# A change to a kernel

A Trainium2 kernel in raw Bass. Each change is traced through the code before it is run; then its result is given, and at the end why.

## The inputs

From the reference program:

~~~python
kernel_name = 'mk_conv_attn_hybrid_d2_conv_nchw256_r4_36733f'
~~~

The reference program's inputs, by name, type and shape:

~~~text
x: float32 [32, 64, 16, 16]
L0_conv_w1: float32 [576, 64]
L0_conv_b1: float32 [576]
L0_conv_w2: float32 [576, 64]
L0_conv_b2: float32 [576]
L0_conv_bias: float32 [64]
L1_attn_rotations: float32 [1, 64, 4, 4]
L1_attn_norm1_g: float32 [64]
L1_attn_norm1_b: float32 [64]
L1_attn_q_w: float32 [64, 64]
L1_attn_kv_w: float32 [64, 128]
L1_attn_norm2_g: float32 [64]
L1_attn_norm2_b: float32 [64]
L1_attn_fc1_w: float32 [64, 256]
L1_attn_fc1_b: float32 [256]
L1_attn_fc2_w: float32 [256, 64]
L1_attn_fc2_b: float32 [64]
L1_ffn_router_w: float32 [8, 64]
L1_ffn_w1: float32 [8, 682, 64]
L1_ffn_w2: float32 [8, 64, 682]
L1_ffn_w3: float32 [8, 682, 64]
~~~

## The kernel

This version passes the check below. Parts that the changes do not touch are left out, as marked.

~~~python
from contextlib import ExitStack
import concourse.bass as bass
from concourse import mybir
from concourse.bass import ds
P = 128
B, C, HH, WW = 32, 64, 16, 16
N = HH * WW
T = B * N
GB = 4
NG = B // GB
GT = GB * N
NJ = GT // P
HASHES, BUCKETS = 4, 8
M = HASHES * BUCKETS
HEADS = 8
DH = C // HEADS
DFF = 4 * C
NE = 8
HID = 682
CF = 5
CR = HID - CF * P
CH = CF + 1
# ... lines 23 to 29 stand in the diff
XS = 2048.0
EPS = 1e-5
TINY = 1e-30
EXP_MASK = 0x7F800000
SCALE_EXP = 127 + 13 + 127
BACK_EXP = 13 + 11
MASKED = -1e30
ALU = mybir.AluOpType
ACT = mybir.ActivationFunctionType
F32 = mybir.dt.float32
F16 = mybir.dt.float16
U32 = mybir.dt.uint32
I32 = mybir.dt.int32
AX = mybir.AxisListType
def hybrid_block(nc, x, conv_bias, rotations, norm1_g, norm1_b, q_w, kv_w, norm2_g, norm2_b,
                 fc1_w, fc1_b, fc2_w, fc2_b, router_w, w1, w2, w3, out):
    with ExitStack() as ctx:
        def sb(name, shape, dt=F32):
            return ctx.enter_context(nc.sbuf_tensor(name, shape, dt))
        def sem(name):
            return ctx.enter_context(nc.semaphore(name))
        rows = nc.dram_tensor("expert_rows", (NE * REG + MT, ROW), F32).ap()
        results = nc.dram_tensor("expert_results", (DUMP, C), F32).ap()
        ident = sb("ident", [P, P])
        ident16 = sb("ident16", [P, P], F16)
        pair_mean = sb("pair_mean", [P, P])
        before = sb("before", [P, P])
# ... lines 57 to 91 left out
        wn = sb("wn", [P, 2, CH, C])
        w2n = sb("w2n", [C, CH * P])
        w_hi = sb("w_hi", [P, 2, CH, C], F16)
        w_lo = sb("w_lo", [P, 2, CH, C], F16)
        w2_parts = sb("w2_parts", [C, 2, CH * P], F16)
        w13 = sb("w13", [P, NE, 2, CH, 2, P], F16)
        w2s = sb("w2s", [P, NE, CH, 2, C], F16)
# ... lines 99 to 149 left out
        silu = ssub[:, :, :, :].rearrange("p b h m -> p b (h m)")
        prob = sb("prob", [P, 2, 4, P])
        prob_t = sb("prob_t", [P, 2, 4, P])
# ... lines 153 to 159 left out
        hbuf = sb("hbuf", [P, 2, CH, MT])
        hparts = hbuf[:, :, :, :].rearrange("p b k n -> p b (k n)").bitcast(F16)\
            .rearrange("p b (k a n) -> p b k a n", k=CH, a=2)
# ... lines 163 to 186 left out
        posall = sb("posall", [P, NE, NJ])
        posk = sb("posk", [P, 2, NE, NJ])
        posf = sb("posf", [P, 2, NJ])
        pos = sb("pos", [P, 2, NJ], U32)
        srow = sb("srow", [P, 2, NJ, ROW])
        cnt8 = sb("cnt8", [P, NE])
        k_rows = sb("k_rows", [P, T // MT])
        over = beq[:, :, :].rearrange("p a k -> p (a k)").rearrange("p (e n) -> p e n", e=NE)
        tiles = sb("tiles", [P, NE])
        tiles_end = sb("tiles_end", [P, NE])
        adjust = sb("adjust", [P, NE])
        g_no = sb("g_no", [P, NS])
        g_row = sb("g_row", [P, NS])
        past = prob[:, :, :, :].rearrange("p b a n -> p (b a n)")[:, 0:NS * NE].rearrange("p (t e) -> p t e", e=NE)
        past_a = prob_t[:, :, :, :].rearrange("p b a n -> p (b a n)")[:, 0:NS * NE].rearrange("p (t e) -> p t e", e=NE)
        n_past = sb("n_past", [P, NS])
        a_past = sb("a_past", [P, NS])
        tile_expert = sb("tile_expert", [P, NS], U32)
        tile_expert_f = sb("tile_expert_f", [P, NS])
        e_no = sb("e_no", [P, NE])
        tile_back = sb("tile_back", [P, NS, 3])
        tile_row = sb("tile_row", [P, NS], U32)
        pad_row = sb("pad_row", [P, NE], U32)
        pad = sb("pad", [P, 2, ROW])
        xin = sb("xin", [P, 2, 2, ROW])
        xs = onehot[:, :, :].rearrange("p a k -> p (a k)").bitcast(F16).rearrange("p (b n) -> p b n", b=2)
# ... lines 213 to 219 stand in the diff
        bk0 = ps("bk0", [P, 512])
        bk12 = ps("bk12", [P, 2, 512])
        bk34 = ps("bk34", [P, 2, 512])
        bk56 = ps("bk56", [P, 2, 512])
        bk7 = ps("bk7", [P, 512])
        bk5, bk6 = bk56[:, 0, :], bk56[:, 1, :]
        t_ps = bk0[:, :]
        gmean_ps = bk0[:, 0:2]
        gvar_ps = bk0[:, 8:10]
        rot_ps = bk5[:, 0:256]
        pool_ps = bk5[:, 256:256 + C + 1]
        poolt_ps = bk5[0:C + 2, 384:512]
        av_ps = bk5[:, 0:4 * (C + HEADS)].rearrange("p (j c) -> p j c", j=4)
        k_ps = bk34[0:C + 1, 0, 0:P]
        v_ps = bk34[:, 0, 256:512].rearrange("p (b c) -> p b c", b=GB)
        fc1_ps = [bk7[:, :], bk6]
        y_ps = bk7[:, :].rearrange("p (j c) -> p j c", j=NJ)
        l_ps = bk12[:, 0, 0:NJ * NE].rearrange("p (j e) -> p j e", j=NJ)
        pos_ps = bk12[:, 1, 0:NE * NJ].rearrange("p (e j) -> p e j", e=NE)
        w13_q = w13[:, :, :, :, :, :].rearrange("p e t k a n -> p e (t k a) n")
        w_turn_ps = bk0[:, :].bitcast(F16)
        waited = sem("waited")
        small_loaded = sem("small_loaded")
        experts_loaded = sem("experts_loaded")
        w2_loaded = sem("w2_loaded")
# ... lines 245 to 250 left out
        h1_ready = sem("h1_ready")
        h3_ready = sem("h3_ready")
        silu_ready = sem("silu_ready")
        h_ready = sem("h_ready")
        h_hi_ready = sem("h_hi_ready")
        h_lo_dve = sem("h_lo_dve")
        h_lo_pool = sem("h_lo_pool")
        ylow_ready = sem("ylow_ready")
# ... lines 259 to 359 left out
        def write_pad(queue, row):
            queue.dma_start(rows[ds(row, MT), :].rearrange("(h p) w -> p h w", h=2), pad[:, :, :])\
# ... lines 362 to 364 left out
        def _(sp):
# ... lines 366 to 388 left out
            def iteration(a=None, b=None, c=None, d=None):
                if a is not None:
                    wait(sp, x_used, a)
                    sp.dma_start(flat, x_groups[ds(a, 1)].rearrange("g p s n -> (g p) s n")).then_inc(x_loaded, 16)
                if c is not None:
                    wait(sp, w_parts_ready, c)
                    for t, w in enumerate((w1, w3)):
                        we = w[ds(c, 1)].rearrange("e h c -> (e h) c")
# ... lines 397 to 399 left out
                    w2e = w2[ds(c, 1)].rearrange("e c h -> (e c) h")
# ... lines 401 to 408 left out
            def load(t, b):
                row = sp.value_load(tile_row[0:1, ds(t, 1)], min_val=0, max_val=NE * REG)
                sp.dma_start(xin[:, b, :, :], rows[ds(row, MT), :].rearrange("(h p) w -> p h w", h=2))\
# ... lines 412 to 414 left out
            with sp.Fori(0, (NT - 1) // 2) as k:
# ... lines 416 to 419 left out
            sp.wait_ge(y_scattered[0], 32 * ((NT + 1) // 2))
            sp.wait_ge(y_scattered[1], 32 * (NT // 2))
            res_v = results.rearrange("(k i j p) c -> i k p j c", k=2, i=NG, p=P)
            def load_results(i, b):
                for k in range(2):
                    sp.dma_start(res[:, b, k, :, :], res_v[ds(i, 1), k].rearrange("i p j c -> (i p) j c"))\
# ... lines 426 to 428 left out
            with sp.Fori(0, NG // 2 - 1) as k:
# ... lines 430 to 433 left out
        def _(pool):
# ... lines 435 to 500 left out
            g.memset(w2n[:, HID:CH * P], 0.0)
# ... lines 502 to 516 left out
            pool.sem_inc(waited, 1)
# ... lines 518 to 539 left out
            def residual(b):
                pool.wait_ge(att_read, 2 * b + 2)
                wait(pool, t2_ready, b)
# ... lines 543 to 545 left out
            def token_sum(b):
                pool.wait_ge(tok_ready, b + 1)
                wait(pool, x2t_ready, b)
# ... lines 549 to 553 left out
            def complete_rows(d):
                wait(pool, scattered, d * 2 * NJ * 16)
# ... lines 556 to 558 left out
                pool.sem_inc(waited, 1)
# ... lines 560 to 562 left out
            def scatter(d, tiles_):
                pool.wait_ge(rows_ready, d + 1)
                pool.wait_ge(pos_ready, d + 1)
                pool.sem_inc(waited, 1)
# ... lines 567 to 571 left out
            def largest_weight(c):
                pool.wait_ge(w_max_ready, c + 1)
                pool.sem_inc(waited, 1)
                g.partition_all_reduce(wmax_all[:, :], wmax[:, :], P, bass.bass_isa.ReduceOp.max)\
                    .then_inc(w_max_all, 1)
            def iteration(a=None, b=None, c=None, d=None):
                run(c, late_rstd, 1)
                run(a, group_rstd)
                run(d, complete_rows)
                run(b, token_sum)
                run(c, largest_weight)
                run(d, scatter, (0, 1, 2, 3))
                run(a, token_rstd)
                run(c, late_rstd, 2)
                run(d, scatter, (4, 5, 6, 7))
                run(b, residual)
            pipeline(pool, iteration)
            def take_route(nth, b, free=None):
                pool.wait_ge(xin_loaded[b], 16 * (nth + 1))
                if free is not None:
                    pool.wait_ge(yout_ready[b], free)
                pool.sem_inc(waited, 1)
                g.tensor_copy(route[:, b, :, :], xin[:, b, :, C:C + 2]).then_inc(route_ready, 1)
            def store(nth, b):
                pool.wait_ge(yout_ready[b], nth + 1)
                pool.sem_inc(waited, 1)
                for h in range(2):
                    g.indirect_dma_start(
                        results[:, :], bass.IndirectOffsetOnAxis(ap=dest[:, b, h:h + 1], axis=0),
# ... lines 601 to 622 stand in the diff
            mm = nc.tensor.matmul
            turn = nc.tensor.transpose
            pe.wait_ge(consts_ready, 2)
            mm(bk12[0:C + 1, 0, 0:C + M + 2 * C], diag_g1[:, :], proj[:, :], start=True, stop=True)
            for a in range(2):
                mm(bk12[:, 1, a:a + 1], fc1_n[0:C, a * P:(a + 1) * P], b2c[:, :], start=True, stop=True)
            turn(bk12[:, 1, 8:8 + NE], router_n[:, :], ident[0:NE, 0:NE]).then_inc(pe_setup, 1)
            pe.wait_ge(dve_setup, DVE_SETUP)
            def pair_means(a):
                wait(pe, n1t_ready, 2 * a)
                pe.wait_ge(mean_ready, a + 1)
                mm(gmean_ps, pair_mean[:, :], mv[:, :, 0], start=True, stop=True).then_inc(gmean_ready, 1)
            def pair_variances(a):
                pe.wait_ge(chvar_ready, a + 1)
                mm(gvar_ps, pair_mean[:, :], chvar[:, :], start=True, stop=True).then_inc(gvar_done, 1)
            def convolution(a, s):
                pe.wait_ge(conv_ready, a + 1)
                if True:
                    for f in range(2):
                        o = t_ps[:, (2 * s + f) * P:(2 * s + f + 1) * P]
                        h0 = f * HH // 2
                        mm(o, xres[:, s, h0:h0 + 8, :], ident[:, :], start=True, stop=False)
                        for dy in range(3):
                            last = mm(o, hsum[:, s, h0 + dy:h0 + dy + 8, :], ident[:, :], start=False, stop=dy == 2)
                if s == 1:
                    last.then_inc(t_ready, 1)
            def turn_n1(a):
                pe.wait_ge(n1_ready, a + 1)
                wait(pe, w_stored, 4 * (a - 1))
                for h in range(2):
                    if h == 1:
                        pe.wait_ge(n1t_ready, 2 * a + 1)
                    for j in range(4):
                        last = turn(bk0[0:C + 1, j * P:(j + 1) * P], n1[:, 4 * h + j, :], ident[:, :])
                    last.then_inc(n1_turned, 1)
            def rotate(b):
                pe.wait_ge(n1t_ready, 2 * b + 2)
                wait(pe, att_read, 2 * b)
                for j in range(NJ):
                    last = mm(rot_ps[:, j * M:(j + 1) * M], n1t[:, j * P:(j + 1) * P], rot_aug[:, :],
                              start=True, stop=True)
                last.then_inc(rot_ready, 1)
            def queries(b):
                wait(pe, probt_ready, 4 * b)
                for h in range(2):
                    last = mm(bk34[0:C + 1, h, :], q_aug[:, :], n1t[:, h * 512:(h + 1) * 512], start=True, stop=True)
                last.then_inc(q_ready, 1)
            def bucket_sums(b):
                pe.wait_ge(onehot_ready, b + 1)
                oh_v = onehot[:, :, :].rearrange("p (j h) k -> p j (h k)", j=NJ)
                for m in range(GB):
                    for f in range(2):
                        j = 4 * (m // 2) + 2 * f + m % 2
                        last = mm(pool_ps[M * m:M * (m + 1), :], oh_v[:, j, :], n1[:, j, :],
                                  start=f == 0, stop=f == 1)
                last.then_inc(pool_ready, 1)
# ... lines 679 to 681 left out
            def keys_values(b):
# ... lines 683 to 686 left out
                for m in range(GB):
                    last = mm(v_ps[:, m, :], pooled_rep[:, m, :, :].rearrange("c h m -> c (h m)"), v_aug[:, :],
                              start=True, stop=True)
                last.then_inc(kv_ready, 1)
            def scores(b, p):
                if p == 0:
                    pe.wait_ge(blk_ready, b + 1)
                if p == 1:
                    wait(pe, pos_ready, b - 1)
                if p >= 2:
                    pe.wait_ge(ssub_ready, 4 * b + p - 1)
                for bp in range(2):
                    j, m = 2 * p + bp, 2 * (p // 2) + bp
                    last = mm(bk12[:, p % 2, bp * 256:(bp + 1) * 256], qt[:, j * P:(j + 1) * P],
                              kblk[:, m, :, :].rearrange("c h m -> c (h m)"), start=True, stop=True)
                last.then_inc(s_ready, 1)
            def turn_prob(b, p):
                pe.wait_ge(prob_ready, 4 * b + p + 1)
                wait(pe, probt_ready, 4 * b + p - 1)
                for a in range(4):
                    last = turn(bk34[:, p % 2, a * P:(a + 1) * P], prob[:, p % 2, a, :], ident[:, :])
                last.then_inc(probt_turned, 1)
            def attend(b, p):
# ... lines 710 to 712 left out
                for bp in range(2):
                    m = 2 * (p // 2) + bp
                    for ch in range(2):
                        last = mm(av_ps[:, 2 * (p % 2) + bp, :], prob_t[:, p % 2, 2 * bp + ch, :],
                                  vblk[:, m, ch, :], start=ch == 0, stop=ch == 1)
                last.then_inc(av_ready, 1)
            def turn_n2(c):
                pe.wait_ge(n2s_ready, c + 1)
                for j in range(NJ):
                    last = turn(bk6.bitcast(F16)[:, j * P:(j + 1) * P], n2s[:, j, :], ident16[:, :])
                last.then_inc(n2_turned, 1)
            def fc1(c, h):
                pe.wait_ge(n2t_ready, c + 1)
                for a in range(2):
# ... lines 727 to 729 left out
                    for part in range(2):
                        last = mm(fc1_ps[a], fc1_p[:, part, a * P:(a + 1) * P], n2t[:, h * 512:(h + 1) * 512],
                                  start=part == 0, stop=part == 1)
                    last.then_inc(fc1_ready, 1)
            def fc2(c):
                for j in range(NJ):
                    if j % 4 == 0:
                        pe.wait_ge(hid_ready, 4 * c + 3 + j // 4)
                    for a in range(2):
                        last = mm(y_ps[:, j, :], hid[:, a, j * P:(j + 1) * P], fc2_s[:, a, :],
                                  start=a == 0, stop=a == 1)
                last.then_inc(y_ready, 1)
            def turn_wtok(c):
                pe.wait_ge(wparts_ready, c + 1)
                for j in range(NJ):
                    last = turn(bk6.bitcast(F16)[:, j * P:(j + 1) * P], wparts[:, j, :], ident16[:, :])
                last.then_inc(wt_turned, 1)
            def router(d):
                pe.wait_ge(wt_ready, d + 1)
                for j in range(NJ):
                    for part in range(2):
                        last = mm(l_ps[:, j, :], wtok_t[:, j * P:(j + 1) * P], router_p[:, part, :],
                                  start=part == 0, stop=part == 1)
                last.then_inc(router_ready, 1)
# ... lines 754 to 757 left out
            def turn_weights(c, part):
                wait(pe, w_stored, 4 * c + part)
                if part == 0:
                    pe.wait_ge(w_parts_ready, c + 1)
                if part == 3:
                    pe.sem_inc(waited, 1)
                    for ch in range(CH):
                        for low in range(2):
                            src = w2_parts[:, low, ch:CF * P:CF] if ch < CF else w2_parts[:, low, CF * P:CH * P]
                            last = turn(bk0[:, :].bitcast(F16)[:, (2 * ch + low) * C:(2 * ch + low + 1) * C], src,
                                        ident16[0:C, 0:C])
                else:
                    pe.sem_inc(waited, 1)
                    for q in range(8 * part, 8 * part + 8):
                        t, ch, low = q // (2 * CH), q // 2 % CH, q % 2
                        for copy in range(2):
                            last = turn(w_turn_ps[copy * C:(copy + 1) * C, (q % 8) * P:(q % 8 + 1) * P],
                                        (w_hi, w_lo)[low][:, t, ch, :], ident16[:, :])
                last.then_inc(w_turned, 1)
# ... lines 777 to 814 left out
            pe.wait_ge(sched_ready, 1)
            xt_ps = bk7[:, :].bitcast(F16)
            def turn_rows(t, b, nth):
                pe.wait_ge(xin_loaded[b], 16 * (nth + 1))
                wait(pe, xs_ready, t)
                for h in range(2):
                    last = turn(xt_ps[:, h * P:(h + 1) * P], xin[:, b, h, 0:C].bitcast(F16), ident16[:, :])
                last.then_inc(xt_turned, 1)
            def expert_of(t):
                return pe.value_load(tile_expert[0:1, ds(t, 1)], min_val=0, max_val=NE - 1)
            def up(t, b, e, between):
                pe.wait_ge(xs_ready, t + 1)
                for q in range(CH // 2):
                    m = (3 * b + q) % 2
                    for w, bank, free, ready in ((0, bk12, silu_ready, h1_ready), (1, bk34, h_ready, h3_ready)):
                        wait(pe, free, 3 * t + q - 1)
                        for ch in range(2):
                            for part in range(2):
                                last = mm(bank[:, m, ch * MT:(ch + 1) * MT],
                                          w13[:, ds(e, 1), w, 2 * q + ch, part, :].rearrange("p o n -> p (o n)"),
                                          xs[:, b, :], start=part == 0, stop=part == 1)
                        last.then_inc(ready, 1)
                    if between is not None and q > 0:
                        between(q - 1)
            def down(t, b, nth, e, h):
# ... lines 840 to 849 stand in the diff
                    last = mm(o[:, 0:C], hparts[:, b, ch, 1, h * P:(h + 1) * P],
                              w2s[:, ds(e, 1), ch, 0, :].rearrange("p o n -> p (o n)"),
                              start=False, stop=ch == CH - 1)
                if h == 1:
                    last.then_inc(e_y_ready, 1)
            turn_rows(0, 0, 0)
            turn_rows(1, 1, 0)
            up(0, 0, expert_of(0), None)
            def two_tiles(k, e0=None):
                if e0 is None:
                    e0 = expert_of(2 * k)
                e1 = expert_of(2 * k + 1)
                turn_rows(2 * k + 2, 0, k + 1)
                up(2 * k + 1, 1, e1, lambda h: down(2 * k, 0, k, e0, h))
                e2 = expert_of(2 * k + 2)
# ... lines 865 to 871 stand in the diff
            def turn_output(k):
                for b in range(2):
                    pe.wait_ge(t3_ready, 2 * k + b + 1)
                    wait(pe, og_ready[b], k)
                    for a in range(4):
                        last = turn(bk12[:, b, a * P:(a + 1) * P], t3[:, b, 2 * a:2 * a + 2, :], ident[:, :])
                    last.then_inc(o_turned[b], 1)
            first_then_loop(pe, NG // 2, turn_output)
        @block.scalar
        def _(act):
            f = nc.scalar.activation
            act.wait_ge(consts_ready, 1)
            def store_tokens(a):
                act.wait_ge(t_ready, a + 1)
                wait(act, tok_used, a)
                f(tok[:, :, :], t_ps.rearrange("p (j c) -> p j c", j=NJ), ACT.Copy).then_inc(tok_ready, 1)
            def squares1(a):
                act.wait_ge(cent1_ready, a + 1)
                f(sq_a[:, :, :], cent_a[:, :, :], ACT.Square).then_inc(sq1_ready, 1)
            def store_n1t(a, h):
                act.wait_ge(n1_turned, 2 * a + h + 1)
                f(n1t[:, h * 512:(h + 1) * 512], bk0[0:C + 1, :], ACT.Copy).then_inc(n1t_ready, 1)
            def store_queries(b):
                act.wait_ge(q_ready, b + 1)
                f(qt[:, :], bk34[0:C + 1, :, :].rearrange("c a n -> c (a n)"), ACT.Copy).then_inc(qt_ready, 1)
            def repeat_pooled(b):
                act.wait_ge(pooledt_ready, b + 1)
                for m in range(GB):
                    ins = f(pooled_rep[:, m, :, :],
                            pooled_t[0:C + 1, M * m:M * (m + 1)].unsqueeze(1).broadcast_to([C + 1, 4, M]), ACT.Copy)
                ins.then_inc(rep_ready, 1)
            def exponentials(b, p):
                act.wait_ge(ssub_ready, 4 * b + p + 1)
                wait(act, probt_turned, 4 * b + p - 1)
                f(prob[:, p % 2, :, :].rearrange("p a n -> p (a n)"),
                  ssub[:, p % 2, :, :].rearrange("p h m -> p (h m)"), ACT.Exp, scale=DH ** -0.5)\
                    .then_inc(prob_ready, 1)
            def store_prob(b, p):
                act.wait_ge(probt_turned, 4 * b + p + 1)
                wait(act, av_ready, 4 * b + p - 1)
                f(prob_t[:, p % 2, :, :].rearrange("p a n -> p (a n)"), bk34[:, p % 2, :], ACT.Copy)\
# ... lines 913 to 916 left out
            def high_n2(c):
                act.wait_ge(n2_ready, c + 1)
                f(n2s[:, :, 0:C], n2[:, :, :], ACT.Copy, scale=XS).then_inc(n2hi_ready, 1)
            def store_n2t(c):
                act.wait_ge(n2_turned, c + 1)
                f(n2t, bk6.bitcast(F16), ACT.Copy).then_inc(n2t_ready, 1)
            def gelus(c, h):
                back = small_back[:, 0:1].bitcast(F32)
                for a in range(2):
                    act.wait_ge(fc1_ready, 4 * c + 2 * h + a + 1)
                    f(hid[:, a, h * 512:(h + 1) * 512], fc1_ps[a], ACT.Gelu, bias=fc1_bias[:, a:a + 1], scale=back)\
# ... lines 928 to 931 left out
            def high_wtok(c):
                act.wait_ge(wtok_ready, c + 1)
                wait(act, rows_ready, c)
                f(wparts[:, :, 0:C], wtok[:, :, :], ACT.Copy, scale=XS).then_inc(whi_ready, 1)
            def store_wtok(c):
                act.wait_ge(wt_turned, c + 1)
                f(wtok_t, bk6.bitcast(F16), ACT.Copy).then_inc(wt_ready, 1)
            def router_exp(d):
                act.wait_ge(lsub_ready, d + 1)
                f(lexp[:, :, :], lsub[:, :, :], ACT.Exp, scale=small_back[:, 1:2].bitcast(F32)).then_inc(lexp_ready, 1)
            def high_weights(c):
                act.wait_ge(w_scale_ready, c + 1)
                wait(act, w_turned, 4 * c)
                for t in range(2):
                    f(w_hi[:, t, :, :].rearrange("p k c -> p (k c)"), wn[:, t, :, :].rearrange("p k c -> p (k c)"),
                      ACT.Copy, scale=wscale[:, t:t + 1].bitcast(F32)).then_inc(w_hi_ready, 1)
                f(w2_parts[:, 0, :], w2n[:, :], ACT.Copy, scale=wscale[0:C, 2:3].bitcast(F32)).then_inc(w_hi_ready, 1)
            def store_weights(c, part):
                act.wait_ge(w_turned, 4 * c + part + 1)
                act.sem_inc(waited, 1)
                f(w13_q[:, ds(c, 1), 8 * part:8 * part + 8, :].rearrange("p o q n -> p (o q n)"),
                  w_turn_ps, ACT.Copy).then_inc(w_stored, 1)
# ... lines 954 to 961 left out
                run(a, store_tokens)
                run(b, exponentials, 0)
                run(b, exponentials, 1)
                run(c, high_weights)
                run(b, store_prob, 0)
                run(a, squares1)
                run(b, store_prob, 1)
                run(c, squares3)
                run(b, exponentials, 2)
                run(b, exponentials, 3)
                run(b, store_prob, 2)
                run(c, store_weights, 0)
                run(b, store_prob, 3)
                run(c, high_wtok)
                run(c, store_weights, 1)
                run(c, store_wtok)
                run(b, squares2)
                run(a, store_n1t, 0)
                run(a, store_n1t, 1)
            pipeline(act, iteration)
            act.wait_ge(sched_ready, 1)
            for e in range(NE // 2, NE):
                write_pad(act, act.value_load(pad_row[0:1, e:e + 1], min_val=0, max_val=NE * REG - MT))
            act.wait_ge(sched_ready, 2)
            def store_xs(t, b):
# ... lines 987 to 1018 stand in the diff
                    act.wait_ge(o_turned[b], k + 1)
                    wait(act, out_stored[b], 16 * k)
                    f(og[:, b, :], bk12[:, b, :], ACT.Copy).then_inc(og_ready[b], 1)
                    act.wait_ge(og_ready[b], k + 1)
                    act.dma_start(out_rows[ds(2 * k + b, 1)].rearrange("g p s n -> (g p) s n"),
                                  og[:, b, :].rearrange("p (s n) -> p s n", s=2)).then_inc(out_stored[b], 16)
            first_then_loop(act, NG // 2, store_output)
            for b in range(2):
                act.wait_ge(out_stored[b], 16 * (NG // 2))
        @block.vector
        def _(dve):
            v = nc.vector
            tt = v.tensor_tensor
            def wide(col, n):
                return col.unsqueeze(2).broadcast_to([col.shape[0], col.shape[1], n])
            setup = [0]
            def setup_done(ins, wait=True):
                setup[0] += 1
                ins.then_inc(dve_setup, 1)
                if wait:
                    dve.wait_ge(dve_setup, setup[0])
            dve.wait_ge(pe_setup, 1)
            setup_done(v.tensor_copy(q_aug[:, 0:C], bk12[0:C + 1, 0, 0:C]), wait=False)
            setup_done(v.tensor_copy(rot_aug[:, :], bk12[0:C + 1, 0, C:C + M]), wait=False)
            setup_done(v.tensor_copy(k_aug[0:C + 1, 0:C], bk12[0:C + 1, 0, C + M:2 * C + M]), wait=False)
            setup_done(v.tensor_copy(v_aug[:, :], bk12[0:C + 1, 0, 2 * C + M:3 * C + M]), wait=False)
            setup_done(v.tensor_copy(router_t[:, :], bk12[:, 1, 8:8 + NE]), wait=False)
            setup_done(v.tensor_scalar(fc1_s[:, :], fc1_n[:, :], g2[:, 0:1], None, ALU.mult), wait=False)
            setup_done(tt(fc1_bias[:, :], bk12[:, 1, 0:2], fc1_bias0[:, :], ALU.add))
            def scales(largest, exponent, scale, back, step_done):
                step_done(v.tensor_scalar(largest, largest, TINY, None, ALU.max))
                step_done(v.tensor_scalar(exponent, largest.bitcast(U32), EXP_MASK, None, ALU.bitwise_and))
                v.tensor_scalar(back, exponent, float(-BACK_EXP << 23), None, ALU.add)
                return v.tensor_scalar(scale, exponent, -1.0, float(SCALE_EXP << 23), ALU.mult, ALU.add)
# ... lines 1053 to 1057 left out
            for m, (full, parts) in enumerate(((fc1_s, fc1_p), (router_t, router_p))):
                by = small_scale[:, m:m + 1].bitcast(F32)
                setup_done(v.tensor_scalar(parts[:, 0, :], full[:, :], by, None, ALU.mult))
                setup_done(v.scalar_tensor_tensor(out=parts[:, 1, :], in0=full[:, :], scalar=by, in1=parts[:, 0, :],
                                                  op0=ALU.mult, op1=ALU.subtract))
            assert setup[0] == DVE_SETUP
# ... lines 1064 to 1071 left out
            def channel_statistics(a):
# ... lines 1073 to 1077 left out
                dve.sem_inc(waited, 1)
                v.bn_aggr(mv[:, 0, :], bst[:, 0, :])
                v.bn_aggr(mv[:, 1, :], bst[:, 1, :]).then_inc(mean_ready, 1)
            def channel_variances(a):
# ... lines 1082 to 1084 left out
                done(tt(dmean[:, :], mv[:, :, 0], gmean_ps, ALU.subtract))
# ... lines 1086 to 1092 left out
            def row_sums(a):
                done = chained("a", a)
                dve.wait_ge(grstd_ready, a + 1)
                for s in range(2):
                    ins = v.tensor_scalar(xpad[:, s, 1:HH + 1, 1:WW + 1], xg[:, s, :, :], gmean[:, s:s + 1],
                                          grstd[:, s:s + 1], ALU.subtract, ALU.mult)
# ... lines 1099 to 1124 left out
            def normalise0(b):
                wait(dve, ut_ready, b)
# ... lines 1127 to 1148 left out
            def key_value_blocks(b):
# ... lines 1150 to 1153 left out
                for ch in range(2):
                    ins = tt(vblk[:, :, ch, 0:C], v_ps,
                             v_mask[:, ch, :].unsqueeze(1).broadcast_to([P, GB, C]), ALU.mult)
                ins.then_inc(blk_ready, 1)
            def centre_scores(b, p):
                done = chained("b", b)
                dve.wait_ge(s_ready, 4 * b + p + 1)
                s_ps = bk12[:, p % 2, :].rearrange("p (h m) -> p h m", m=M)
                done(v.tensor_reduce(smax[:, p % 2, :], s_ps, AX.X, ALU.max))
                wait(dve, prob_ready, 4 * b + p - 1)
                tt(ssub[:, p % 2, :, :], s_ps, wide(smax[:, p % 2, :], M), ALU.subtract).then_inc(ssub_ready, 1)
            def attended(b, s):
# ... lines 1166 to 1170 left out
                if s == 0:
                    wait(dve, x2t_ready, b)
# ... lines 1173 to 1187 left out
            def low_n2(c):
                dve.wait_ge(n2_ready, c + 1)
                dve.wait_ge(n2hi_ready, c + 1)
                v.scalar_tensor_tensor(out=n2s[:, :, C:2 * C], in0=n2[:, :, :], scalar=XS, in1=n2s[:, :, 0:C],
                                       op0=ALU.mult, op1=ALU.subtract).then_inc(n2s_ready, 1)
            def centre3(c):
# ... lines 1194 to 1199 left out
                v.tensor_copy(t2_all[:, ds(c, 1), :, :].rearrange("p o j c -> p (o j c)"),
# ... lines 1201 to 1204 left out
            def low_wtok(c):
                dve.wait_ge(wtok_ready, c + 1)
                dve.wait_ge(whi_ready, c + 1)
                v.scalar_tensor_tensor(out=wparts[:, :, C:2 * C], in0=wtok[:, :, :], scalar=XS,
                                       in1=wparts[:, :, 0:C], op0=ALU.mult, op1=ALU.subtract).then_inc(wparts_ready, 1)
            def centre_logits(d):
# ... lines 1211 to 1213 left out
                tt(lsub[:, :, :], l_ps, wide(lmax[:, :], NE), ALU.subtract).then_inc(lsub_ready, 1)
# ... lines 1215 to 1264 left out
            def weight_scales(c):
# ... lines 1266 to 1277 left out
                dve.sem_inc(waited, 1)
                v.tensor_copy(wback[:, ds(c, 1), :].rearrange("p o t -> p (o t)"), wfactor[:, :])
            def low_weights(c):
                flat = "p k c -> p (k c)"
                for t in range(2):
                    dve.wait_ge(w_hi_ready, 3 * c + t + 1)
                    v.scalar_tensor_tensor(
                        out=w_lo[:, t, :, :].rearrange(flat), in0=wn[:, t, :, :].rearrange(flat),
                        scalar=wscale[:, t:t + 1].bitcast(F32), in1=w_hi[:, t, :, :].rearrange(flat),
                        op0=ALU.mult, op1=ALU.subtract)
                dve.wait_ge(w_hi_ready, 3 * c + 3)
                v.scalar_tensor_tensor(
                    out=w2_parts[:, 1, :], in0=w2n[:, :], scalar=wscale[0:C, 2:3].bitcast(F32),
                    in1=w2_parts[:, 0, :], op0=ALU.mult, op1=ALU.subtract).then_inc(w_parts_ready, 1)
            def store_weights(c, part):
                dve.wait_ge(w_turned, 4 * c + part + 1)
                dve.sem_inc(waited, 1)
                if part == 2:
                    dst, src = w13_q[:, ds(c, 1), 16:24, :].rearrange("p o q n -> p (o q n)"), w_turn_ps
                else:
                    dst = w2s[:, ds(c, 1), :, :, :].rearrange("p o k a c -> p (o k a c)")
                    src = bk0[:, :].bitcast(F16)[:, 0:CH * 2 * C]
                v.tensor_copy(dst, src).then_inc(w_stored, 1)
            def iteration(a=None, b=None, c=None, d=None):
# ... lines 1302 to 1338 left out
                assert all(groups[k] is None or count[k] == STEPS[k] for k in STEPS), count
# ... lines 1340 to 1348 left out
            step_done(v.tensor_copy(cnt8[:, :], bk7[:, 0:NE]))
            nk = T // MT
            step_done(tt(over[:, :, :], wide(cnt8[:, :], nk), k_rows[:, :].unsqueeze(1).broadcast_to([P, NE, nk]),
                         ALU.is_gt))
            step_done(v.tensor_reduce(tiles[:, :], over[:, :, :], AX.X, ALU.add))
            tt(pad_row[:, :], cnt8[:, :], region[:, :, 0], ALU.add)
            v.tensor_scalar(adjust[:, :], tiles[:, :], -float(MT), float(REG), ALU.mult, ALU.add)
            step_done(v.tensor_tensor_scan(tiles_end[:, :], ones[:, 0:NE], tiles[:, :], 0.0, ALU.mult, ALU.add))
            step_done(tt(past[:, :, :], wide(g_no[:, :], NE), tiles_end[:, :].unsqueeze(1).broadcast_to([P, NS, NE]),
                         ALU.is_ge))
            step_done(v.tensor_reduce(n_past[:, :], past[:, :, :], AX.X, ALU.add))
            v.tensor_scalar(tile_expert[:, :], n_past[:, :], float(NE - 1), None, ALU.min)
            v.tensor_scalar(tile_expert_f[:, :], n_past[:, :], float(NE - 1), None, ALU.min)
            step_done(tt(past_a[:, :, :], past[:, :, :], adjust[:, :].unsqueeze(1).broadcast_to([P, NS, NE]),
                         ALU.mult))
            step_done(v.tensor_reduce(a_past[:, :], past_a[:, :, :], AX.X, ALU.add))
            step_done(tt(a_past[:, :], a_past[:, :], g_row[:, :], ALU.add))
            v.tensor_scalar(tile_row[:, :], a_past[:, :], float(NE * REG), None, ALU.min).then_inc(sched_ready, 1)
            dve.wait_ge(sched_ready, 1)
            step_done(tt(past[:, :, :], wide(tile_expert_f[:, :], NE),
                         e_no[:, :].unsqueeze(1).broadcast_to([P, NS, NE]), ALU.is_equal))
            for w in range(3):
                back = wback[:, :, w].unsqueeze(1).broadcast_to([P, NS, NE])
                step_done(tt(past_a[:, :, :], past[:, :, :], back, ALU.mult))
                step_done(v.tensor_reduce(tile_back[:, :, w], past_a[:, :, :], AX.X, ALU.add))
# ... lines 1374 to 1415 stand in the diff
                    dve.wait_ge(res_loaded[b], 32 * (k + 1))
                    wait(dve, o_turned[b], k)
                    tt(t3[:, b, :, :], res[:, b, 0, :, :], res[:, b, 1, :, :], ALU.add).then_inc(t3_sum, 1)
                    dve.wait_ge(t3_sum, 2 * k + b + 1)
                    tt(t3[:, b, :, :].rearrange("p j c -> p (j c)"), t3[:, b, :, :].rearrange("p j c -> p (j c)"),
                       t2_all[:, ds(2 * k + b, 1), :, :].rearrange("p o j c -> p (o j c)"), ALU.add)\
                        .then_inc(t3_ready, 1)
            first_then_loop(dve, NG // 2, add_results)
DVE_SETUP = 14
STEPS = dict(a=7, b=14, c=3, d=21, w=4)
def wait(engine, semaphore, value):
    if not isinstance(value, int) or value > 0:
        engine.wait_ge(semaphore, value)
def run(group, step, *args):
    if group is not None:
        step(group, *args)
def pipeline(engine, iteration):
    iteration(a=0)
    iteration(a=1, b=0)
    iteration(a=2, b=1, c=0)
    with engine.Fori(0, NG - 3) as i:
        iteration(a=i + 3, b=i + 2, c=i + 1, d=i)
# ... lines 1438 to 1449 stand in the diff
    import numpy as np
    import concourse.bacc as bacc
    from concourse.bass_utils import run_bass_kernel_spmd
    names = ["x", "L0_conv_bias", "L1_attn_rotations", "L1_attn_norm1_g", "L1_attn_norm1_b", "L1_attn_q_w",
             "L1_attn_kv_w", "L1_attn_norm2_g", "L1_attn_norm2_b", "L1_attn_fc1_w", "L1_attn_fc1_b",
             "L1_attn_fc2_w", "L1_attn_fc2_b", "L1_ffn_router_w", "L1_ffn_w1", "L1_ffn_w2", "L1_ffn_w3"]
    nc = bacc.Bacc("TRN2", target_bir_lowering=False, num_devices=1)
    arrays, args = {}, []
    for name in names:
        a = np.ascontiguousarray(inputs[name])
        arrays[f"in_{name}"] = a
        args.append(nc.dram_tensor(f"in_{name}", a.shape, mybir.dt.from_np(a.dtype), kind="ExternalInput").ap())
    out = nc.dram_tensor("out_0", (B, C, HH, WW), F32, kind="ExternalOutput").ap()
    hybrid_block(nc, *args, out)
    r = run_bass_kernel_spmd(nc, [arrays], core_ids=[0])
    return r.results[0]["out_0"]
~~~

## The check

Each version is built for the chip and then run in the instruction-level simulator with its race detector on. The run must end, and the outputs must be finite and agree with the reference within bounds. A version can fail by a data race, a semaphore race, a deadlock, NaN or inf, wrong values, a read of memory that it has not written, or a refusal by the build. The simulator fills memory that was never written with NaN and refuses most reads of bytes that still belong to an earlier tile. The race detector takes semaphore waits and drains, with what follows from them, as order. Queue order serves between TensorE's matmuls and transposes, except in the row-tile case below; on another engine it does not order a compute instruction's write after an earlier compute instruction's read, whatever the distance. It also counts as data races, when nothing orders them, two engines on one PSUM bank and 32-partition quadrant, reads included; two matmuls from different row tiles of one tiling mode into one bank and quadrant; and two Pool instructions in which different Q7 cores both read or both write the same 16 partitions, the cores being counted from each operand's start partition. A wait on an engine's compute instruction covers its earlier compute instructions. Most reads of SBUF or PSUM bytes last written under another tensor's name are refused, padding included.

## Change 1, to the kernel above

~~~diff
--- before.py
+++ after.py
@@ -23,7 +23,7 @@
 MT = 256
 REG = T + MT
 NT = (2 * T + NE * (MT - 1)) // MT
-UNROLLED = 2
+UNROLLED = 3
 NS = NT + 1
 ROW = C + 2
 DUMP = 2 * T
@@ -213,7 +213,8 @@
         route = sb("route", [P, 2, 2, 2])
         dest = sb("dest", [P, 2, 2], U32)
         yout = att[:, :, 0:2, :]
-        units = prob[:, :, :, :].rearrange("p b a n -> p b (a n)")
+        units = [prob[:, 0, :, :].rearrange("p a n -> p (a n)"), prob[:, 1, :, :].rearrange("p a n -> p (a n)"),
+                 prob_t[:, 0, :, :].rearrange("p a n -> p (a n)")]
         ylow = sb("ylow", [P, 2, 2, C])
         def ps(name, shape, dt=F32):
             return ctx.enter_context(nc.psum_tensor(name, shape, dt))
@@ -601,22 +602,24 @@
                         yout[:, b, h, :], None, bounds_check=DUMP - 1, oob_is_err=False)\
                         .then_inc(y_scattered[b], 16)
             def low_units(t, b):
-                q = CH // 2 - 1
-                m = (3 * b + q) % 2
-                pool.wait_ge(h_hi_ready, 3 * t + q + 1)
-                g.tensor_tensor(hparts[:, b, 2 * q:2 * q + 2, 1, :],
-                                units[:, m, :].rearrange("p (k n) -> p k n", k=2), hparts[:, b, 2 * q:2 * q + 2, 0, :],
-                                ALU.subtract).then_inc(h_lo_pool, 1)
+                pool.wait_ge(h_hi_ready, 3 * t + 1)
+                g.tensor_tensor(hparts[:, b, 0:2, 1, :], units[0].rearrange("p (k n) -> p k n", k=2),
+                                hparts[:, b, 0:2, 0, :], ALU.subtract).then_inc(h_lo_pool, 1)
             take_route(0, 0)
             take_route(0, 1)
             low_units(0, 0)
-            with pool.Fori(0, (NT - 1) // 2) as k:
-                low_units(2 * k + 1, 1)
+            low_units(1, 1)
+            def two_tiles(k, last=False):
                 take_route(k + 1, 0, k + 1)
+                low_units(2 * k + 2, 0)
                 store(k, 0)
-                low_units(2 * k + 2, 0)
-                take_route(k + 1, 1, k + 1)
+                if not last:
+                    take_route(k + 1, 1, k + 1)
+                    low_units(2 * k + 3, 1)
                 store(k, 1)
+            with pool.Fori(0, (NT - 3) // 2) as k:
+                two_tiles(k)
+            two_tiles((NT - 3) // 2, last=True)
             store((NT - 1) // 2, 0)
         @block.tensor
         def _(pe):
@@ -840,10 +843,10 @@
                 if h == 0:
                     wait(pe, yout_ready[b], nth)
                 for ch in range(CH):
-                    if h == 0 and ch % 2 == 0:
-                        pe.wait_ge(h_lo_dve, 2 * t + min(ch // 2, 1) + 1)
-                    if h == 0 and ch == CH - 2:
+                    if h == 0 and ch == 0:
                         pe.wait_ge(h_lo_pool, t + 1)
+                    if h == 0 and ch in (2, 4):
+                        pe.wait_ge(h_lo_dve, 2 * t + ch // 2)
                     o = bk56[:, b, h * 2 * C:(h + 1) * 2 * C]
                     mm(o, hparts[:, b, ch, 0, h * P:(h + 1) * P],
                        w2s[:, ds(e, 1), ch, :, :].rearrange("p o a n -> p (o a n)"), start=ch == 0, stop=False)
@@ -865,7 +868,7 @@
                 turn_rows(2 * k + 3, 1, k + 1)
                 up(2 * k + 2, 0, e2, lambda h: down(2 * k + 1, 1, k, e1, h))
                 return e2
-            first_then_loop(pe, (NT - 1) // 2, two_tiles, UNROLLED)
+            first_then_loop(pe, (NT - 1) // 2, two_tiles, first=2, unrolled=UNROLLED)
             e = expert_of(NT - 1)
             for h in range(2):
                 down(NT - 1, 0, (NT - 1) // 2, e, h)
@@ -987,32 +990,35 @@
                 act.wait_ge(xt_turned, t + 1)
                 wait(act, h3_ready, 3 * t - 3)
                 f(xs[:, b, :], bk7[:, :].bitcast(F16)[:, 0:MT], ACT.Copy).then_inc(xs_ready, 1)
-            def silus(t, b):
+            def silu_of(t, b, q):
                 back = tile_back[:, ds(t, 1), 0:1].rearrange("p o n -> p (o n)")
-                for q in range(CH // 2):
-                    m = (3 * b + q) % 2
-                    act.wait_ge(h1_ready, 3 * t + q + 1)
-                    wait(act, h_ready, 3 * t + q - 1)
-                    act.sem_inc(waited, 1)
-                    f(silu[:, m, :], bk12[:, m, :], ACT.Silu, scale=back).then_inc(silu_ready, 1)
-                    if not (isinstance(t, int) and t == 0 and q == 0):
-                        high_units(t if q > 0 else t - 1, b if q > 0 else 1 - b, (q - 1) % 3)
+                m = (3 * b + q) % 2
+                act.wait_ge(h1_ready, 3 * t + q + 1)
+                wait(act, h_ready, 3 * t + q - 1)
+                act.sem_inc(waited, 1)
+                f(silu[:, m, :], bk12[:, m, :], ACT.Silu, scale=back).then_inc(silu_ready, 1)
             def high_units(t, b, q):
                 act.wait_ge(h_ready, 3 * t + q + 1)
                 wait(act, e_y_ready, t - 1)
-                m = (3 * b + q) % 2
-                f(hparts[:, b, 2 * q:2 * q + 2, 0, :], units[:, m, :].rearrange("p (k n) -> p k n", k=2), ACT.Copy)\
+                f(hparts[:, b, 2 * q:2 * q + 2, 0, :], units[q].rearrange("p (k n) -> p k n", k=2), ACT.Copy)\
                     .then_inc(h_hi_ready, 1)
+            def one_tile(t, b):
+                if not (isinstance(t, int) and t == 0):
+                    high_units(t - 1, 1 - b, 2)
+                silu_of(t, b, 0)
+                if not (isinstance(t, int) and t == NT - 1):
+                    store_xs(t + 1, 1 - b)
+                silu_of(t, b, 1)
+                high_units(t, b, 0)
+                silu_of(t, b, 2)
+                high_units(t, b, 1)
+            def two_tiles(k):
+                one_tile(2 * k + 1, 1)
+                one_tile(2 * k + 2, 0)
             store_xs(0, 0)
-            store_xs(1, 1)
-            silus(0, 0)
-            def two_tiles(k):
-                store_xs(2 * k + 2, 0)
-                silus(2 * k + 1, 1)
-                store_xs(2 * k + 3, 1)
-                silus(2 * k + 2, 0)
-            first_then_loop(act, (NT - 1) // 2, two_tiles)
-            high_units(NT - 1, 0, CH // 2 - 1)
+            one_tile(0, 0)
+            first_then_loop(act, (NT - 1) // 2, two_tiles, first=2, unrolled=UNROLLED)
+            high_units(NT - 1, 0, 2)
             out_rows = out.rearrange("b c h w -> (b c) (h w)").rearrange("(g s p) n -> g p s n", g=NG, s=2)
             def store_output(k):
                 for b in range(2):
@@ -1374,42 +1380,47 @@
             v.tensor_copy(cnt[:, :], ones[:, 0:1]).then_inc(sched_ready, 1)
             def low_units(t, b, q):
                 dve.wait_ge(h_hi_ready, 3 * t + q + 1)
+                tt(hparts[:, b, 2 * q:2 * q + 2, 1, :], units[q].rearrange("p (k n) -> p k n", k=2),
+                   hparts[:, b, 2 * q:2 * q + 2, 0, :], ALU.subtract).then_inc(h_lo_dve, 1)
+            def gated(t, b, q):
+                factor = tile_back[:, ds(t, 1), 1:2].rearrange("p o n -> p (o n)")
                 m = (3 * b + q) % 2
-                hi = hparts[:, b, 2 * q:2 * q + 2, 0, :]
-                tt(hparts[:, b, 2 * q:2 * q + 2, 1, :], units[:, m, :].rearrange("p (k n) -> p k n", k=2), hi,
-                   ALU.subtract).then_inc(h_lo_dve, 1)
-            def gated(t, b):
-                back = tile_back[:, ds(t, 1), 1:2].rearrange("p o n -> p (o n)")
-                for q in range(CH // 2):
-                    m = (3 * b + q) % 2
-                    dve.wait_ge(silu_ready, 3 * t + q + 1)
-                    dve.wait_ge(h3_ready, 3 * t + q + 1)
-                    wait(dve, *((h_lo_dve, 2 * t), (h_lo_pool, t), (h_lo_dve, 2 * t + 1))[q])
-                    v.scalar_tensor_tensor(out=units[:, m, :], in0=bk34[:, m, :], scalar=back, in1=silu[:, m, :],
-                                           op0=ALU.mult, op1=ALU.mult).then_inc(h_ready, 1)
-                    if q > 0:
-                        low_units(t, b, q - 1)
+                dve.wait_ge(silu_ready, 3 * t + q + 1)
+                dve.wait_ge(h3_ready, 3 * t + q + 1)
+                wait(dve, *((h_lo_pool, t), (h_lo_dve, 2 * t - 1), (h_lo_dve, 2 * t))[q])
+                v.scalar_tensor_tensor(out=units[q], in0=bk34[:, m, :], scalar=factor, in1=silu[:, m, :],
+                                       op0=ALU.mult, op1=ALU.mult).then_inc(h_ready, 1)
             def gate_out(t, b, nth):
-                back = tile_back[:, ds(t, 1), 2:3].rearrange("p o n -> p (o n)")
+                factor = tile_back[:, ds(t, 1), 2:3].rearrange("p o n -> p (o n)")
                 y = bk56[:, b, 0:4 * C].rearrange("p (h a c) -> p h a c", h=2, a=2)
                 dve.wait_ge(e_y_ready, t + 1)
                 dve.wait_ge(route_ready, t + 1)
                 wait(dve, y_scattered[b], 32 * nth)
                 v.tensor_copy(dest[:, b, :], route[:, b, :, 1])
-                v.tensor_scalar(ylow[:, b, :, :], y[:, :, 1, :], back, None, ALU.mult).then_inc(ylow_ready, 1)
+                v.tensor_scalar(ylow[:, b, :, :], y[:, :, 1, :], factor, None, ALU.mult).then_inc(ylow_ready, 1)
                 dve.wait_ge(ylow_ready, t + 1)
-                v.scalar_tensor_tensor(out=ylow[:, b, :, :], in0=y[:, :, 0, :], scalar=back, in1=ylow[:, b, :, :],
+                v.scalar_tensor_tensor(out=ylow[:, b, :, :], in0=y[:, :, 0, :], scalar=factor, in1=ylow[:, b, :, :],
                                        op0=ALU.mult, op1=ALU.add).then_inc(ysum_ready, 1)
                 dve.wait_ge(ysum_ready, t + 1)
                 tt(yout[:, b, :, :], ylow[:, b, :, :], wide(route[:, b, :, 0], C), ALU.mult)\
                     .then_inc(yout_ready[b], 1)
-            gated(0, 0)
+            def one_tile(t, b, nth):
+                first = isinstance(t, int) and t < 1
+                if not first:
+                    low_units(t - 1, 1 - b, 2)
+                gated(t, b, 0)
+                if not (isinstance(t, int) and t < 2):
+                    gate_out(t - 2, b, nth)
+                gated(t, b, 1)
+                gated(t, b, 2)
+                low_units(t, b, 1)
             def two_tiles(k):
-                gated(2 * k + 1, 1)
-                gate_out(2 * k, 0, k)
-                gated(2 * k + 2, 0)
-                gate_out(2 * k + 1, 1, k)
-            first_then_loop(dve, (NT - 1) // 2, two_tiles, UNROLLED)
+                one_tile(2 * k + 1, 1, k - 1)
+                one_tile(2 * k + 2, 0, k)
+            one_tile(0, 0, 0)
+            first_then_loop(dve, (NT - 1) // 2, two_tiles, first=2, unrolled=UNROLLED)
+            low_units(NT - 1, 0, 2)
+            gate_out(NT - 2, 1, (NT - 2) // 2)
             gate_out(NT - 1, 0, (NT - 1) // 2)
             def add_results(k):
                 for b in range(2):
@@ -1438,12 +1449,13 @@
     iteration(b=NG - 1, c=NG - 2, d=NG - 3)
     iteration(c=NG - 1, d=NG - 2)
     iteration(d=NG - 1)
-def first_then_loop(engine, n, body, unrolled=1):
-    body(0)
-    assert (n - 1) % unrolled == 0
-    with engine.Fori(0, (n - 1) // unrolled) as k:
+def first_then_loop(engine, n, body, first=1, unrolled=1):
+    for k in range(first):
+        body(k)
+    assert (n - first) % unrolled == 0
+    with engine.Fori(0, (n - first) // unrolled) as k:
         carried = ()
-        for m in range(1, unrolled + 1):
+        for m in range(first, first + unrolled):
             said = body(k * unrolled + m, *carried)
             carried = () if said is None else (said,)
 def kernel(**inputs):
~~~

### Trace

1. Hunks in order.
- UNROLLED goes from 2 to 3.
- `units` becomes three [P, 512] views: prob[:,0], prob[:,1], prob_t[:,0].
- Pool: `low_units` takes q=0 instead of q=2; the take_route/low/store order changes and the last pair is peeled.
- PE `down`: new waits on h_lo_pool and h_lo_dve; the loop runs with first=2.
- ACT: `silus` is split into silu_of, high_units and one_tile; store_xs moves.
- DVE: low units q=1 and q=2, gated split per q, gate_out(t-2) inside tile t, new tail.
- `first_then_loop` gains `first`.

2. Trip counts. T=8192, so NT=(16384+2040)//256=71 and (NT-1)//2=35. With first=2 and unrolled=3, 33%3=0, giving 11 trips. The bodies are 0, 1, then 3k+2..3k+4 with k=0..10, ending at 34. The other callers keep first=1, unrolled=1 and n=4: body(0), then 1..3, as before. On PE the carried e2 is dropped between static bodies, but `expert_of(2 * k)` reloads it.

3. Who owns the bytes of units[2]? prob_t is [P,2,4,128] fp32, so its slot 0 is 512 words. `past_a` covers 72*8=576 words of the same tensor, which includes all of slot 0. The last access is the w=2 reduce in `step_done`. The definition of step_done is left out, but its use on a chain of dependent DVE steps matches `setup_done`, which waits. Attention's use of prob_t lies before past_a's writes, and those already cover these bytes. The new write has the same tensor name, and gated(t,2) writes before ACT or DVE reads. No SBUF is added.

4. Can gated overwrite units[q] too early? Its waits are `(h_lo_pool, t), (h_lo_dve, 2 * t - 1), (h_lo_dve, 2 * t)`. DVE issues low(t,1) as increment 2t+1 and low(t,2) as 2t+2; Pool's low(t,0) is t+1.
- t=0: values 0, -1, 0 are skipped; nothing was read before.
- t=1: 1, 1, 2 are low(0,0), low(0,1), low(0,2).
- t=70: 70, 139, 140 are the lows of tile 69.

The ACT reader is covered too, because every low first waits for that q's h_hi_ready. ACT's increments come as high(t,0), high(t,1), high(t,2), i.e. 3t+1, 3t+2, 3t+3, matching the waits.

5. Does `down` read parts not yet made? ch 0-1 wait for h_lo_pool t+1, ch 2 for h_lo_dve 2t+1, ch 4 for 2t+2. For t=0 that is 1, 1, 2, which are exactly q=0, 1, 2. The h=1 half follows h=0 on the same queue. Overwriting hparts[b] waits for e_y_ready t-1 on ACT, so tile t-2's down is complete, and the low writers inherit that through h_hi_ready.

6. silu and the PSUM banks. m=(3b+q)%2 is still the parity of 3t+q. silu_of waits for h_ready 3t+q-1, so use n-2 of silu[m] is finished; PE's waits at 3t+q-1 protect bk12[m] and bk34[m]. The neighbouring use is in the other bank. The Trainium skill's PSUM page makes two engines on one bank and quadrant an error; these waits separate them. For y, down(t) waits for yout_ready[b] nth, so gate_out(t-2) has left bk56[:,b], while down(t-1) uses the other bank.

7. xs and bk7. store_xs(t+1) waits for xt_turned t+2 and h3_ready 3t, so tile t-1 no longer reads xs[1-b]. PE issues turn_rows(t+1) before up(t), and that needs xs_ready t+1, given by store_xs(t) after silu(t-1,0). No circle appears. At the end t=70 is an expression, so store_xs(71) still runs; turn_rows(71) gives xt_turned 72.

8. Does the late gate_out deadlock with Pool? Start: Pool takes routes 0 and 1, then low 0 and low 1. At k=0 take_route(1,0,1) waits for gate_out(0), which stands after gated(2,0). gated(2,0) needs h_lo_pool 2, already issued by low(0), low(1), and up(2) q=0. gate_out(0) needs e_y_ready 1 from down(0), inside up(1). It passes; then low(2) follows and take_route(1,1,1) waits for gate_out(1), after gated(3,0), which needs h_lo_pool 3. low(2) stands ahead of that take_route, so this closes.
Middle k: the same holds with low(2k+2) ahead of the wait for gate_out(2k+1), and low(2k+3) ahead of the next wait for gate_out(2k+2). gate_out(2k+2) needs y_scattered[0] 32(k+1), from store(k,0), which is issued before.

9. Loads. The waits ahead of `load` are left out. If a reload waits for its slot's route, load(2k+2) needs take_route(k,0), hence gate_out(2k-2) after gated(2k,0); up(2k) is ahead of turn_rows(2k+2) on PE. load(2k+3) needs gate_out(2k-1) after gated(2k+1,0); up(2k+1) is ahead of turn_rows(2k+3). Even the strict form makes progress.

10. DVE against PE and ACT inside a tile. gated(t,2) needs up q=2, behind down(t-1,h=0). That needs h_lo_dve 2t, which is low(t-1,2), first in DVE's tile t, after ACT's high(t-1,2), first in ACT's tile t. Its h_ready 3t comes from gated(t-1,2), issued in tile t-1. The low(t,1) at the end waits for h_hi_ready 3t+2; ACT reaches it after silu(t,2), whose h1 is issued in the same q=2 group. No circle.

11. Tails. The Pool loop has k=0..33; peeled k=34 takes route 35 of b=0, low(70), store(34,0), store(34,1), then store(35,0). Routes: 36+35=71; lows: 71. DVE ends with low(70,2), gate_out(69,1,34) and gate_out(70,0,35), which needs y_scattered[0] 1120 after 35 stores. down(70) needs h_lo_dve 142 and yout_ready[0] 35, from gate_out(68) in tile 70. SP's waits, 32*36 and 32*35, are met exactly. For nth: tile 3 calls gate_out(1,1,0) and tile 4 calls gate_out(2,0,1).

12. gate_out's reuse. ylow and dest are rewritten after y_scattered[b] 32*nth, whose stores waited for yout_ready[b]; hence the earlier DVE read is ordered. Route is rewritten only after `free` on yout_ready. Each counter that is waited for in the expert tile loop has one source engine, so no foreign increment meets a wait there. Pool's operands are SBUF only, all from partition 0, so the Q7 cores keep their own partitions.

13. The weightiest new access is gated(t,2) writing prob_t slot 0; for t>0 `(h_lo_dve, 2 * t)` closes it, and at t=0 the step_done chain does. The other risk, a Pool-DVE circle, is opened by low(2k+2) preceding the blocking take_route. No fault remains in the printed lines; the forecast is a pass.

Verdict before the run: it passes the check (chance of passing: 88 in 100).

### Result

The version passed the check.

## Why change 1 passed

A near version deadlocked:

~~~text
DeadlockException: Deadlock detected!
simulate(): machine quiescent with 27 timeline(s) still parked — deadlock:
  core 0 I-268: parked on SemWait { wait: SyncWait { sync_type: semaphore, id: 124, ant_name: Some("y_scattered0"), wait_mode: sem_ge_imm, wait_value: Some(1152), wait_reg: None }, receive_overhead_ns: 0 }
  core 0 I-4903: parked on SemWait { wait: SyncWait { sync_type: semaphore, id: 128, ant_name: Some("t3_ready"), wait_mode: sem_ge_imm, wait_value: Some(1), wait_reg: None }, receive_overhead_ns: 29 }
[cut]
~~~

From that version to this one:

~~~diff
--- before.py
+++ after.py
@@ -610,11 +610,15 @@
             low_units(0, 0)
             low_units(1, 1)
-            with pool.Fori(0, (NT - 1) // 2) as k:
+            def two_tiles(k, last=False):
                 take_route(k + 1, 0, k + 1)
                 low_units(2 * k + 2, 0)
                 store(k, 0)
-                take_route(k + 1, 1, k + 1)
-                low_units(2 * k + 3, 1)
+                if not last:
+                    take_route(k + 1, 1, k + 1)
+                    low_units(2 * k + 3, 1)
                 store(k, 1)
+            with pool.Fori(0, (NT - 3) // 2) as k:
+                two_tiles(k)
+            two_tiles((NT - 3) // 2, last=True)
             store((NT - 1) // 2, 0)
         @block.tensor
~~~

The easiest place to break is the end of Pool's sequence. Its `low_units` now waits with `pool.wait_ge(h_hi_ready, 3 * t + 1)` and is called for tiles ahead of the stores. ACT raises h_hi_ready three times per tile for tiles 0 to 70, so 213 in all. The peeled `two_tiles((NT - 3) // 2, last=True)` skips `take_route(k + 1, 1, k + 1)` and `low_units(2 * k + 3, 1)` at k=34. The last low is then tile 70, needing 211, and the stores follow.

The near version ran the whole body for k=0 to 34. At k=34 `low_units(2 * k + 3, 1)` meant tile 71 and a wait for 214, which nothing can supply. Its take_route could pass, since tile 71's rows are loaded for turn_rows. Pool therefore stopped before `store(k, 1)` and the closing `store((NT - 1) // 2, 0)`. Store 34 of buffer 0 had gone out, leaving y_scattered0 at 35*32=1120. The message shows the wait for 1152, which is `32 * ((NT + 1) // 2)`. t3_ready 1 is parked downstream, since results are loaded only after that wait. The printed part of the message does not show Pool's own wait; the count from the code gives it. The rule comes from the code: a wait may not exceed the increments that exist.

On a chip. No chip run of this version is shown, and a pass in the simulator leaves that open.

The trace in hindsight. The forecast was right. Step 11 decided it: the calls ahead of the loop, 34 loop trips and the peeled k=34 give 71 lows and 71 routes, and SP's 32*36 and 32*35 are met exactly. It did not set the 71 lows against ACT's 213 increments of h_hi_ready, which is what the peel protects, but step 4 holds the needed pairing. Steps 8 and 10 recount correctly for the Pool, DVE, PE and ACT order.



Step 3 rested on the left-out body of step_done, and step 9 on the left-out waits ahead of `load`, argued for an assumed strict form. The pass settles both for the simulator: no race on prob_t and no circle through the reloads.

To carry over. When a pipelined loop is shifted so that one engine runs ahead, evaluate its last trip in numbers and compare the highest value it waits for with the total increments the producer makes, peeling included.
